# Causal attention: a new interleaving of the four pipeline stages on TensorE, ScalarE and VectorE, with the high/low split of Q and K done one operand at a time

A Trainium2 kernel in raw Bass, reviewed for correctness before it was run.

## The reference

~~~python
import numpy as np
import jax
import jax.numpy as jnp
def _softmax(x, axis=-1):
    return jax.nn.softmax(x, axis=axis)
def _gelu(x):
    return jax.nn.gelu(x, approximate=True)
def _silu(x):
    return jax.nn.silu(x)
def _sigmoid(x):
    return jax.nn.sigmoid(x)
def _layernorm(x, axis=-1, eps=1e-05):
    m = jnp.mean(x, axis=axis, keepdims=True)
    v = jnp.var(x, axis=axis, keepdims=True)
    return (x - m) / jnp.sqrt(v + eps)
def _scatter_add(tgt, idx, src, axis=0):
    return tgt.at[idx].add(src)
def _segment_sum(src, seg, n):
    return jax.ops.segment_sum(src, seg, n)
kernel_name = 'mk_prb_d2_jaxref_r8_509bee'
def setup_inputs(seed: int=0):
    np.random.seed(seed)
    _w = jnp.asarray
    def _L0_attn_setup():
        import jax, jax.numpy as jnp
        import numpy as np
        import math
        B, N, D, H = (1, 512, 128, 16)
        HS = D // H
        NEG_INF = -10000.0
        key = jax.random.key(seed)
        k1, k2, k3, k4, k5 = jax.random.split(key, 5)
        return {'encodings': jax.random.normal(k1, (B, N, D), dtype=jnp.float32), 'attn_W': jax.random.normal(k2, (D, 3 * D), dtype=jnp.float32) * 0.02, 'attn_b': jax.random.normal(k3, (3 * D,), dtype=jnp.float32) * 0.02, 'out_W': jax.random.normal(k4, (D, D), dtype=jnp.float32) * 0.02, 'out_b': jax.random.normal(k5, (D,), dtype=jnp.float32) * 0.02}
    _L0_attn_in = _L0_attn_setup()
    def _L0_ffn_setup():
        import jax, jax.numpy as jnp
        import numpy as np
        TOP_K = 2
        key = jax.random.key(seed)
        ks = jax.random.split(key, 6)
        B, T, D, H, E = (4, 256, 128, 512, 8)
        s = 0.02
        return {'x': jax.random.normal(ks[0], (B, T, D), dtype=jnp.float32), 'Wg': jax.random.normal(ks[1], (E, D), dtype=jnp.float32) * s, 'W1': jax.random.normal(ks[2], (E, H, D), dtype=jnp.float32) * s, 'b1': jax.random.normal(ks[3], (E, H), dtype=jnp.float32) * s, 'W2': jax.random.normal(ks[4], (E, D, H), dtype=jnp.float32) * s, 'b2': jax.random.normal(ks[5], (E, D), dtype=jnp.float32) * s}
    _L0_ffn_in = _L0_ffn_setup()
    def _L1_attn_setup():
        import jax, jax.numpy as jnp
        import numpy as np
        DIM = 128
        key = jax.random.key(seed)
        kx, kw = jax.random.split(key)
        x = jax.random.normal(kx, (4, 256, DIM), dtype=jnp.float32)
        W_qkv = jax.random.normal(kw, (3 * DIM, DIM), dtype=jnp.float32) * DIM ** (-0.5)
        return {'x': x, 'W_qkv': W_qkv}
    _L1_attn_in = _L1_attn_setup()
    def _L1_ffn_setup():
        import jax, jax.numpy as jnp
        import numpy as np
        H = 128
        DFF = 512
        E_ROUTED = 7
        TOP_K = 2
        def _swiglu(flat, gate_w, up_w, down_w):
            g = flat @ gate_w.T
            up = flat @ up_w.T
            return jax.nn.silu(g) * up @ down_w.T
        key = jax.random.key(seed)
        ks = jax.random.split(key, 8)
        s = 0.02
        return {'x': jax.random.normal(ks[0], (4, 256, H), jnp.float32), 'shared_up': jax.random.normal(ks[1], (DFF, H), jnp.float32) * s, 'shared_gate': jax.random.normal(ks[2], (DFF, H), jnp.float32) * s, 'shared_down': jax.random.normal(ks[3], (H, DFF), jnp.float32) * s, 'routed_up': jax.random.normal(ks[4], (E_ROUTED, DFF, H), jnp.float32) * s, 'routed_gate': jax.random.normal(ks[5], (E_ROUTED, DFF, H), jnp.float32) * s, 'routed_down': jax.random.normal(ks[6], (E_ROUTED, H, DFF), jnp.float32) * s, 'router_w': jax.random.normal(ks[7], (E_ROUTED, H), jnp.float32) * 0.02}
    _L1_ffn_in = _L1_ffn_setup()
    _d = {'L0_attn_encodings': _L0_attn_in['encodings'], 'L0_attn_attn_W': _L0_attn_in['attn_W'], 'L0_attn_attn_b': _L0_attn_in['attn_b'], 'L0_attn_out_W': _L0_attn_in['out_W'], 'L0_attn_out_b': _L0_attn_in['out_b'], 'L0_ffn_Wg': _L0_ffn_in['Wg'], 'L0_ffn_W1': _L0_ffn_in['W1'], 'L0_ffn_b1': _L0_ffn_in['b1'], 'L0_ffn_W2': _L0_ffn_in['W2'], 'L0_ffn_b2': _L0_ffn_in['b2'], 'L1_attn_W_qkv': _L1_attn_in['W_qkv'], 'L1_ffn_shared_up': _L1_ffn_in['shared_up'], 'L1_ffn_shared_gate': _L1_ffn_in['shared_gate'], 'L1_ffn_shared_down': _L1_ffn_in['shared_down'], 'L1_ffn_routed_up': _L1_ffn_in['routed_up'], 'L1_ffn_routed_gate': _L1_ffn_in['routed_gate'], 'L1_ffn_routed_down': _L1_ffn_in['routed_down'], 'L1_ffn_router_w': _L1_ffn_in['router_w']}
    _x0 = _d['L0_attn_encodings']
    _d['L0_attn_encodings'] = jax.random.normal(jax.random.fold_in(jax.random.key(seed), 1), (32, 256, 128), dtype=_x0.dtype)
    del _x0
    return _d
def reference(L0_attn_encodings, L0_attn_attn_W, L0_attn_attn_b, L0_attn_out_W, L0_attn_out_b, L0_ffn_Wg, L0_ffn_W1, L0_ffn_b1, L0_ffn_W2, L0_ffn_b2, L1_attn_W_qkv, L1_ffn_shared_up, L1_ffn_shared_gate, L1_ffn_shared_down, L1_ffn_routed_up, L1_ffn_routed_gate, L1_ffn_routed_down, L1_ffn_router_w):
    def _L0_attn_ref(encodings, attn_W, attn_b, out_W, out_b):
        import jax, jax.numpy as jnp
        import numpy as np
        import math
        B, N, D, H = (1, 512, 128, 16)
        HS = D // H
        NEG_INF = -10000.0
        b, n, d = encodings.shape
        qkv = encodings @ attn_W + attn_b
        qkv = qkv.reshape(b, n, H, 3 * HS).transpose(0, 2, 1, 3)
        q, k, v = jnp.split(qkv, 3, axis=-1)
        scores = jnp.einsum('bhki,bhqi->bhkq', k, q) / math.sqrt(HS)
        mask = jnp.arange(n)[:, None] <= jnp.arange(n)[None, :]
        scores = jnp.where(mask, scores, jnp.float32(NEG_INF))
        prob = jax.nn.softmax(scores, axis=2)
        combined = jnp.einsum('bhkq,bhkl->bhql', prob, v)
        out = combined.transpose(0, 2, 1, 3).reshape(b, n, d)
        return out @ out_W + out_b
    def _L0_ffn_ref(x, Wg, W1, b1, W2, b2):
        import jax, jax.numpy as jnp
        import numpy as np
        TOP_K = 2
        B, T, D = x.shape
        N = B * T
        xf = x.reshape(N, D)
        logits = jnp.einsum('nd,ed->ne', xf, Wg)
        top_logits, top_idx = jax.lax.top_k(logits, TOP_K)
        top_w = jax.nn.softmax(top_logits, axis=-1)
        h = jax.nn.gelu(jnp.einsum('nd,ehd->neh', xf, W1) + b1[None], approximate=False)
        all_out = jnp.einsum('neh,edh->ned', h, W2) + b2[None]
        selected = jnp.take_along_axis(all_out, top_idx[:, :, None], axis=1)
        out = jnp.sum(selected * top_w[:, :, None], axis=1)
        return out.reshape(B, T, D)
    def _L1_attn_ref(x, W_qkv):
        import jax, jax.numpy as jnp
        import numpy as np
        DIM = 128
        qkv = jnp.einsum('bnd,ed->bne', x, W_qkv)
        B, N, _ = qkv.shape
        qkv = qkv.reshape(B, N, 3, DIM).transpose(2, 0, 1, 3)
        q, k, v = (qkv[0], qkv[1], qkv[2])
        scale = DIM ** (-0.5)
        attn = jnp.einsum('bnd,bmd->bnm', q * scale, k)
        attn = jax.nn.softmax(attn, axis=-1)
        out = jnp.einsum('bnm,bmd->bnd', attn, v)
        return out
    def _L1_ffn_ref(x, shared_up, shared_gate, shared_down, routed_up, routed_gate, routed_down, router_w):
        import jax, jax.numpy as jnp
        import numpy as np
        H = 128
        DFF = 512
        E_ROUTED = 7
        TOP_K = 2
        def _swiglu(flat, gate_w, up_w, down_w):
            g = flat @ gate_w.T
            up = flat @ up_w.T
            return jax.nn.silu(g) * up @ down_w.T
        orig_shape = x.shape
        flat = x.reshape(-1, H)
        out = _swiglu(flat, shared_gate, shared_up, shared_down)
        logits = flat @ router_w.T
        probs = jax.nn.softmax(logits, axis=-1)
        top_vals, top_idx = jax.lax.top_k(probs, TOP_K)
        top_vals = top_vals / (top_vals.sum(-1, keepdims=True) + 1e-09)
        combine = jnp.sum(jax.nn.one_hot(top_idx, E_ROUTED, dtype=flat.dtype) * top_vals[..., None], axis=1)
        routed = jnp.zeros_like(flat)
        for e in range(E_ROUTED):
            eo = _swiglu(flat, routed_gate[e], routed_up[e], routed_down[e])
            routed = routed + combine[:, e:e + 1] * eo
        return (out + routed).reshape(orig_shape)
    x = L0_attn_encodings
    xn = _layernorm(x, axis=-1)
    x = x + _L0_attn_ref(xn, L0_attn_attn_W, L0_attn_attn_b, L0_attn_out_W, L0_attn_out_b) + _L0_ffn_ref(xn, L0_ffn_Wg, L0_ffn_W1, L0_ffn_b1, L0_ffn_W2, L0_ffn_b2)
    xn = _layernorm(x, axis=-1)
    x = x + _L1_attn_ref(xn, L1_attn_W_qkv) + _L1_ffn_ref(xn, L1_ffn_shared_up, L1_ffn_shared_gate, L1_ffn_shared_down, L1_ffn_routed_up, L1_ffn_routed_gate, L1_ffn_routed_down, L1_ffn_router_w)
    return x
_drawn_inputs = setup_inputs
def setup_inputs(seed=0):
    import zlib
    import numpy as np
    out = dict(_drawn_inputs(seed))
    spreads = {}
    factors = {'L0_attn_attn_W': 6.237,
     'L0_attn_attn_b': 8.0,
     'L0_attn_out_W': 5.272,
     'L0_ffn_b1': 8.0,
     'L0_ffn_b2': 3.639,
     'L1_ffn_shared_up': 4.884,
     'L1_ffn_shared_gate': 4.876,
     'L1_ffn_shared_down': 4.838,
     'L1_ffn_routed_up': 6.899,
     'L1_ffn_routed_gate': 6.948,
     'L1_ffn_routed_down': 6.907,
     'L1_ffn_router_w': 8.0}
    for name, (base, spread) in spreads.items():
        noise = np.random.default_rng([zlib.crc32(name.encode()), seed]).standard_normal(out[name].shape)
        drawn = base * np.exp(spread * noise) if base else spread * noise
        out[name] = jnp.asarray(drawn.astype(out[name].dtype))
    for name, factor in factors.items():
        out[name] = (out[name] * factor).astype(out[name].dtype)
    return out
~~~

## The kernel before

This version passed the check below.

Parts that the change does not touch are left out, as marked.

~~~python
from contextlib import ExitStack
import numpy as np
import concourse.bass as bass
from concourse import mybir
from concourse.alu_op_type import AluOpType as ALU
F32 = mybir.dt.float32
F32R = mybir.dt.float32r
BF16 = mybir.dt.bfloat16
I32 = mybir.dt.int32
ACT = mybir.ActivationFunctionType
AX = mybir.AxisListType
P = 128
D = 128
BATCH, SEQ = 32, 256
TOKENS = BATCH * SEQ
TILES = TOKENS // P
GROUP = 4
GROUPS = TILES // GROUP
H, HS = 16, D // 16
HG, HM = 4, 4
MAX_ROW = 96
HID = 512
CH = HID // P
E0, E1 = 8, 7
TOP = 2
FT = 256
NT0, NT1 = ((TOP * TOKENS + e * (FT - 1)) // FT for e in (E0, E1))
ROWS = FT * (NT0 + 1)
ZEROED = 16 * P
NEG = -1.0e30
EPS = 1e-5
C_ID, C_TRI, C_ONE, C_MB, C_RM, C_REV, C_TB = 0, 128, 256, 384, 512, 520, 528
C_ALL = C_TB + NT0
# ... lines 34 to 45 left out
def half_selectors():
    sel = np.zeros((P, 2, 2, HG, P), np.float32)
    for which, low_part in enumerate((2, 1)):
        for part in range(3):
            for g in range(HG):
                for n in range(HM * HS):
                    sel[HM * HS * g + n, which, int(part == low_part), g, 32 * part + n] = 1.0
    return sel.reshape(P, -1)
class Routing:
    def __init__(self, ctx, nc, name, experts, tiles):
        sb = lambda n, s, d: ctx.enter_context(nc.sbuf_tensor(f"{name}_{n}", s, d))
# ... lines 57 to 63 left out
def norm_and_route(nc, layer, x, xn, xnT, const, const_bf, gateT, routing, gated_softmax, background,
                   x_in=None, const_loaded=None, const_bf_set=None, results=None):
    E = routing.experts
    ident = const[:, C_ID:C_ID + P]
    with ExitStack() as ctx:
        sb = lambda n, s, d=F32: ctx.enter_context(nc.sbuf_tensor(f"{layer}_{n}", s, d))
        pb = lambda n, s, d=F32: ctx.enter_context(nc.psum_tensor(f"{layer}_{n}", s, d))
        sem = lambda n: ctx.enter_context(nc.semaphore(f"{layer}_{n}"))
# ... lines 72 to 111 left out
        def _(dve):
# ... lines 113 to 129 left out
            def moments(g, i):
# ... lines 131 to 135 left out
                nc.vector.tensor_tensor(mean[i][:], m_even, m_odd, ALU.add)
                nc.vector.tensor_tensor(dmean[i][:], m_even, m_odd, ALU.subtract).then_inc(moments_ready, 1)
                nc.vector.tensor_tensor(var[i][:], q_even, q_odd, ALU.add).then_inc(moments_ready, 1)
                dve.wait_ge(moments_ready, 5 * g + 3)
# ... lines 140 to 143 left out
            def inverse_root(g, i):
# ... lines 145 to 151 left out
                for n, op in enumerate(ops):
                    op().then_inc(stats_ready, 1)
                    if n + 1 < len(ops):
                        dve.wait_ge(stats_ready, 6 * g + n + 1)
            def step(g, i, turn, stages):
                if 0 in stages:
                    take_group(g, i, turn)
                if 1 in stages:
                    inverse_root(g - 1, 1 - i)
                if 0 in stages:
                    moments(g, i)
                if 3 in stages:
                    dve.wait_ge(logit_ready, g - 2)
                    nc.vector.tensor_copy(logits[:, bass.ds(GROUP * (g - 3), GROUP), :], logit_ps[1 - i][:]).then_inc(logit_read, 1)
# ... lines 166 to 181 left out
            if gated_softmax:
                chained(nc.vector.tensor_tensor(base[:], logits[:], wide(top1), ALU.subtract))
                nc.vector.tensor_tensor(t1[:], top2[:], top1[:], ALU.subtract).then_inc(exp_asked, 1)
                dve.wait_ge(exp_ready, 1)
                chained(nc.vector.reduce_sum(t2[:], score[:], AX.X))
# ... lines 187 to 193 left out
            else:
                nc.vector.tensor_tensor(t1[:], top2[:], top1[:], ALU.subtract).then_inc(exp_asked, 1)
                dve.wait_ge(exp_ready, 1)
                chained(nc.vector.tensor_scalar(t2[:], t1[:], 1.0, None, ALU.add))
# ... lines 198 to 210 left out
            chained(nc.vector.tensor_tensor_scan(ends[:], const[:, C_ONE:C_ONE + E], padded[:], 0.0, ALU.mult, ALU.add))
            chained(nc.vector.tensor_tensor(starts[:], ends[:], padded[:], ALU.subtract))
            chained(nc.vector.tensor_tensor(upto[:], upto[:], here, ALU.subtract))
            chained(nc.vector.tensor_tensor(upto[:], upto[:], before, ALU.add))
            chained(nc.vector.tensor_tensor(base[:], upto[:], starts[:].unsqueeze(1).to_broadcast([P, TILES, E]), ALU.add))
# ... lines 216 to 227 left out
        def _(sp):
            def step(g, i, turn, stages):
                if 1 in stages:
                    sp.wait_ge(xn_ready, g)
                    sp.dma_start(xn[:, bass.ds(GROUP * (g - 1), GROUP), :], xn_now[1 - i][:]).then_inc(xn_kept[1 - i], 16)
                if 2 in stages:
                    sp.wait_ge(xnT_ready, g - 1)
                    sp.dma_start(xnT[:, bass.ds(GROUP * P * (g - 2), GROUP * P)], xnT_now[i][:]).then_inc(xnT_kept[i], 16)
# ... lines 236 to 262 left out
        def _(act):
# ... lines 264 to 271 left out
            def take_turned(g, i, turn):
# ... lines 273 to 275 left out
                nc.scalar.activation(xnT_now[i][:], turned[i][:], ACT.Copy).then_inc(xnT_ready, 1)
            def step(g, i, turn, stages):
                if 0 in stages:
                    act.wait_ge(var_ready, g + 1)
                    wait(act, stats_ready, 6 * (g - 1))
                    nc.scalar.activation(root[i][:], var[i][:], ACT.Sqrt).then_inc(root_ready, 1)
                if 1 in stages:
                    normalise(g - 1, 1 - i, turn - 1 + i)
                if 2 in stages:
                    take_turned(g - 2, i, turn - 1)
            steps(act, step)
# ... lines 287 to 291 left out
        def _(pe):
# ... lines 293 to 298 left out
            def score_experts(g, i):
# ... lines 300 to 304 left out
                last.then_inc(logit_ready, 1)
            def step(g, i, turn, stages):
                if 1 in stages:
                    turn_group(g - 1, 1 - i)
                if 2 in stages:
                    score_experts(g - 2, i)
            if const_loaded is not None:
# ... lines 312 to 319 left out
START = 16
UNROLL = 6
NY = 3
# ... lines 323 to 347 left out
def expert_tiles(nc, layer, tiles, const, packs, gated, routed, rows_in, rows_out, routing, x=None, xnT=None, out=None):
    ident = const[:, C_ID:C_ID + P]
    W = pack_cols(gated)
    S = FT // P
    with ExitStack() as ctx:
        sb = lambda n, s, d=F32: ctx.enter_context(nc.sbuf_tensor(f"{layer}_{n}", s, d))
        pb = lambda n, s, d=F32: ctx.enter_context(nc.psum_tensor(f"{layer}_{n}", s, d))
        sem = lambda n: ctx.enter_context(nc.semaphore(f"{layer}_{n}"))
# ... lines 356 to 558 left out
def causal_attention(nc, x, xnT, const, const_bf, w_q, w_k, w_v, b_qk, b_v, w_out, b_out, selectors, scatter,
# ... lines 560 to 563 left out
    with ExitStack() as ctx:
        sb = lambda n, s, d=F32: ctx.enter_context(nc.sbuf_tensor(f"att_{n}", s, d))
        pb = lambda n, s, d=F32: ctx.enter_context(nc.psum_tensor(f"att_{n}", s, d))
        sem = lambda n: ctx.enter_context(nc.semaphore(f"att_{n}"))
        select = sb("select", [P, 2, 2, HG, P], F32R)
        xT = [sb(f"xT{i}", [P, SEQ]) for i in range(2)]
        full = sb("full", [P, 2, SEQ])
        high, low = (sb(n, [P, 2, SEQ], F32R) for n in ("high", "low"))
        q_rows = [sb(f"q_rows{i}", [P, HG, SEQ], F32R) for i in range(2)]
        k_rows = sb("k_rows", [P, HG, SEQ])
# ... lines 574 to 588 left out
        xT_in = [sem(f"xT_in{i}") for i in range(2)]
        qk_filled, qk_biased, high_set, halves, stack_q, stack_k, q_ready, k_kept, k_ready, v_filled, v_ready = (
            sem(n) for n in ("qk_filled", "qk_biased", "high_set", "halves", "stack_q", "stack_k", "q_ready", "k_kept",
                             "k_ready", "v_filled", "v_ready"))
        s_ready, max_ready, minus_high, minus_ready, max_turned, rows_ready = (
# ... lines 594 to 616 left out
        def _(pe):
            def project_qk(s, p):
                pe.wait_ge(xT_in[p], 8 * (s - p) + 16)
                wait(pe, rows_ready, 2 * s - 3)
                wait(pe, q_ready, 2 * s)
                for which, w in enumerate((w_q, w_k)):
                    last = nc.tensor.matmul(bank_m[0][:, which * SEQ:(which + 1) * SEQ], w[:], xT[p][:],
                                            start=(which == 0), stop=(which == 1), skip_group_check=True)
                last.then_inc(qk_filled, 1)
            def stack(s, which, half):
                if half == 0:
                    pe.wait_ge(halves, 2 * s + 1 + which)
                    if which == 1:
                        wait(pe, v_ready, s)
                else:
                    pe.wait_ge((q_ready, k_kept)[which], 2 * s + 1)
                for g in range(2):
                    for n, part in enumerate((high, low)):
                        last = nc.tensor.matmul(bank_m[which][:, g * SEQ:(g + 1) * SEQ], select[:, which, n, 2 * half + g, :],
                                                part[:, which, :], start=(g + n == 0), stop=(g + n == 2), skip_group_check=True)
                last.then_inc((stack_q, stack_k)[which], 1)
            def project_v(s, p):
                wait(pe, rows_ready, 2 * s)
                pe.wait_ge(k_kept, 2 * s + 2)
                for t in range(2):
                    last = nc.tensor.matmul(bank_m[1][:, t * D:(t + 1) * D], xT[p][:, t * P:(t + 1) * P], w_v[:],
                                            start=(t == 0), stop=(t == 1), skip_group_check=True)
                last.then_inc(v_filled, 1)
            def scores(s, p, first, end):
                for u in range(first, end):
                    g, t, pair = u // 4, u // 2 % 2, u % 2
                    if u % 8 == 0:
                        pe.wait_ge(q_ready, 2 * s + u // 8 + 1)
                        pe.wait_ge(k_ready, 2 * HM * s + HM * (u // 8 + 1))
                    bank = bank_s[u % 2]
                    wait(pe, max_ready, 16 * s + (u - 1))
                    for k in range(2):
                        nc.tensor.matmul(bank[:, k, :], q_rows[p][:, g, t * P:(t + 1) * P], k_member[p][:, g, 2 * pair + k, :],
                                         start=(k == 0), stop=False, skip_group_check=True)
                    nc.tensor.matmul(bank[:, :, t * P:(t + 1) * P], ident_bf, causal,
                                     start=False, stop=True, skip_group_check=True).then_inc(s_ready, 1)
            def turn_maxima(s, half, stages):
                pe.wait_ge(minus_ready, s + 1)
                if "A" in stages:
                    pe.wait_ge((q_ready, k_kept)[half], 2 * s + 4)
                elif half == 0:
                    pe.wait_ge(rows_ready, 2 * s - 1)
                else:
                    pe.wait_ge(v_ready, s + 1)
                for g in range(2):
                    for t in range(2):
                        last = nc.tensor.matmul(bank_m[half][MAX_ROW:MAX_ROW + 2 * HM, g * SEQ + t * P:g * SEQ + (t + 1) * P],
                                                minus_max[:, t, 2 * half + g, :, :].rearrange("p a m -> p (a m)"), ident_bf,
                                                start=(g + t == 0), stop=(g + t == 2), skip_group_check=True)
                last.then_inc(max_turned, 1)
            def shifted(s, p, g, pair):
                n = 2 * g + pair
                if n == 0:
                    pe.wait_ge(rows_ready, 2 * s + 1)
                if n == 4:
                    pe.wait_ge(rows_ready, 2 * s + 2)
                wait(pe, exp_a, 8 * s + n - 1)
                for k in range(2):
                    last = nc.tensor.matmul(bank_a[pair][:, k, :], k_member[p][:, g, 2 * pair + k, 0:P], q_rows[p][:, g, :],
                                            start=(k == 0), stop=(k == 1), skip_group_check=True)
                last.then_inc(a_ready, 1)
                wait(pe, exp_b, 8 * s + n)
                for k in range(2):
                    last = nc.tensor.matmul(bank_b[:, k, :], k_member[p][:, g, 2 * pair + k, P:2 * P], q_rows[p][:, g, :],
                                            start=(k == 0), stop=(k == 1), skip_group_check=True)
                last.then_inc(b_ready, 1)
            def weigh(s, p, g):
                pe.wait_ge(probs_ready, 8 * s + 2 * g + 2)
                if g == 0:
                    wait(pe, out_taken, s)
                if g == 2:
                    pe.wait_ge(oT_ready, 2 * s + 1)
                at = (g % 2) * SEQ
                for m in range(HM):
                    nc.tensor.matmul(bank_m[2][32 * m:32 * m + 32, at:at + SEQ], v_ones[p][:, 0, HM * g + m, :], probs_a[g % 2][:, m, :],
                                     start=True, stop=False, skip_group_check=True)
                for m in range(HM):
                    last = nc.tensor.matmul(bank_m[2][32 * m:32 * m + 32, at + P:at + SEQ], v_ones[p][:, 1, HM * g + m, :],
                                            probs_b[g % 2][:, m, :], start=False, stop=True, skip_group_check=True)
                last.then_inc(weighed, 1)
            def turn_back(s, t):
                pe.wait_ge(oT_ready, 2 * s + 2)
                if t == 1:
                    pe.wait_ge(otok_ready, 2 * s + 1)
                for g in range(HG):
                    last = nc.tensor.transpose(bank_m[2][:, g * P:(g + 1) * P], oT[:, g, t * P:(t + 1) * P], ident)
                last.then_inc(back_filled, 1)
            def to_columns(s):
                pe.wait_ge(otok_ready, 2 * s + 2)
                for t in range(2):
                    last = nc.tensor.transpose(bank_m[2][:, t * P:(t + 1) * P], o_tok[t][:].rearrange("p h d -> p (h d)"), ident)
                last.then_inc(cols_filled, 1)
            def project_out(s):
                pe.wait_ge(cols_ready, s + 1)
                for t in range(2):
                    last = nc.tensor.matmul(bank_m[2][:, t * D:(t + 1) * D], o_cols[:, t * P:(t + 1) * P], w_out[:],
                                            start=(t == 0), stop=(t == 1), skip_group_check=True)
                last.then_inc(out_filled, 1)
            def step(t, p, stages):
                a, b, c, d = (t - i for i in range(4))
                A, B, C, D_ = (n in stages for n in "ABCD")
                q = 1 - p
                if B: scores(b, q, 0, 2)
                if D_: turn_back(d, 0)
                if A: project_qk(a, p)
                if B: scores(b, q, 2, 3)
                if C: shifted(c, p, 0, 0)
                if B: scores(b, q, 3, 4)
                if D_: turn_back(d, 1)
                if C: shifted(c, p, 0, 1)
                if B: scores(b, q, 4, 5)
                if B: project_v(b, q)
                if D_: to_columns(d)
                if B: scores(b, q, 5, 6)
                if C: shifted(c, p, 1, 0)
                if B: scores(b, q, 6, 7)
                if D_: project_out(d)
                if C: shifted(c, p, 1, 1)
                if B: scores(b, q, 7, 8)
                if A: stack(a, 0, 0)
                if C: weigh(c, p, 0)
                if B: scores(b, q, 8, 9)
                if A: stack(a, 1, 0)
                if C: shifted(c, p, 2, 0)
                if B: scores(b, q, 9, 10)
                if C: weigh(c, p, 1)
                if B: scores(b, q, 10, 11)
                if C: shifted(c, p, 2, 1)
                if B: scores(b, q, 11, 12)
                if C: shifted(c, p, 3, 0)
                if B: scores(b, q, 12, 13)
                if A: stack(a, 0, 1)
                if B: scores(b, q, 13, 14)
                if C: shifted(c, p, 3, 1)
                if B: scores(b, q, 14, 15)
                if A: stack(a, 1, 1)
                if B: scores(b, q, 15, 16)
                if C: weigh(c, p, 2)
                if C: weigh(c, p, 3)
                for half in range(2):
                    if B: turn_maxima(b, half, stages)
            pe.wait_ge(constants_set, 1)
            steps(pe, step)
        @block.sync
        def _(sp):
            def load(s, p):
                wait(sp, v_filled, s - 1)
                sp.dma_start(xT[p][:], xnT[:, bass.ds(s * SEQ, SEQ)]).then_inc(xT_in[p], 16)
            for s in range(2):
                load(s, s)
            with sp.Fori(0, BATCH // 2 - 1) as r:
                for p in range(2):
                    load(2 * r + (2 + p), p)
            for p in range(2):
                sp.wait_ge(xT_in[p], 8 * BATCH)
        @block.scalar
        def _(act):
            def add_bias(s):
                act.wait_ge(qk_filled, s + 1)
                wait(act, halves, 2 * s)
                for which in range(2):
                    nc.scalar.activation(full[:, which, :], bank_m[0][:, which * SEQ:(which + 1) * SEQ], ACT.Identity,
                                         bias=b_qk[:, which:which + 1]).then_inc(qk_biased, 1)
            def keep_k(s, half):
                act.wait_ge(stack_k, 2 * s + half + 1)
                wait(act, k_ready, 2 * HM * s - HM + HM * half)
                nc.scalar.activation(k_rows[:, 2 * half:2 * half + 2, :], bank_m[1][:].rearrange("p (g q) -> p g q", g=2),
                                     ACT.Identity, bias=const[:, C_RM + HM:C_RM + HM + 1]).then_inc(k_kept, 1)
            def exponentials(s, g, pair):
                n = 2 * g + pair
                act.wait_ge(a_ready, 8 * s + n + 1)
                wait(act, weighed, 4 * s + (g - 1))
                two = slice(2 * pair, 2 * pair + 2)
                nc.scalar.activation(probs_a[g % 2][:, two, :], bank_a[pair][:], ACT.Exp, scale=HS ** -0.5).then_inc(exp_a, 1)
                act.wait_ge(b_ready, 8 * s + n + 1)
                nc.scalar.activation(probs_b[g % 2][:, two, :], bank_b[:, :, P:2 * P], ACT.Exp, scale=HS ** -0.5).then_inc(exp_b, 1)
            def keep_maxima(s, p, half):
                act.wait_ge(max_turned, 2 * s + half + 1)
                at = slice(MAX_ROW, MAX_ROW + 2 * HM)
                nc.scalar.activation(q_rows[p][at, 2 * half:2 * half + 2, :], bank_m[half][at, :].rearrange("p (g q) -> p g q", g=2),
                                     ACT.Copy).then_inc(rows_ready, 1)
            def keep_oT(s, half):
                act.wait_ge(weighed, 4 * s + 2 * half + 2)
                nc.scalar.activation(oT[:, 2 * half:2 * half + 2, :], bank_m[2][:].rearrange("p (g q) -> p g q", g=2),
                                     ACT.Copy).then_inc(oT_ready, 1)
            def keep_cols(s):
                act.wait_ge(cols_filled, s + 1)
                nc.scalar.activation(o_cols[:], bank_m[2][:, 0:SEQ], ACT.Copy).then_inc(cols_ready, 1)
            def step(t, p, stages):
                a, b, c, d = (t - i for i in range(4))
                A, B, C, D_ = (n in stages for n in "ABCD")
                q = 1 - p
                if A: add_bias(a)
                if C: exponentials(c, 0, 0)
                if C: exponentials(c, 0, 1)
                if D_: keep_cols(d)
                if C: exponentials(c, 1, 0)
                if C: exponentials(c, 1, 1)
                if A: keep_k(a, 0)
                if C: exponentials(c, 2, 0)
                if C: keep_oT(c, 0)
                if C: exponentials(c, 2, 1)
                if C: exponentials(c, 3, 0)
                if C: exponentials(c, 3, 1)
                if A: keep_k(a, 1)
                if C: keep_oT(c, 1)
                for half in range(2):
                    if B: keep_maxima(b, q, half)
            steps(act, step)
        @block.vector
        def _(dve):
            def split(s):
                for which in range(2):
                    dve.wait_ge(qk_biased, 2 * s + which + 1)
                    wait(dve, (stack_q, stack_k)[which], 2 * s)
                    nc.vector.tensor_copy(high[:, which, :], full[:, which, :]).then_inc(high_set, 1)
                for which in range(2):
                    dve.wait_ge(high_set, 2 * s + which + 1)
                    nc.vector.tensor_tensor(low[:, which, :], full[:, which, :], high[:, which, :].bitcast(F32),
                                            ALU.subtract).then_inc(halves, 1)
            def keep_q(s, p, half):
                dve.wait_ge(stack_q, 2 * s + half + 1)
                wait(dve, b_ready, 8 * s - 12 + 4 * half)
                nc.vector.tensor_copy(q_rows[p][:, 2 * half:2 * half + 2, :],
                                      bank_m[0][:].rearrange("p (g q) -> p g q", g=2)).then_inc(q_ready, 1)
            def keep_v(s, p):
                dve.wait_ge(v_filled, s + 1)
                wait(dve, weighed, 4 * s - 4)
                nc.vector.tensor_tensor(v_ones[p][:, :, :, 0:HS], bank_m[1][:, 0:2 * D].rearrange("p (t h d) -> p t h d", t=2, h=H),
                                        b_v[:].rearrange("p (h d) -> p h d", h=H).unsqueeze(1).to_broadcast([P, 2, H, HS]),
                                        ALU.add).then_inc(v_ready, 1)
            def reduce(s, first, end):
                for u in range(first, end):
                    t, h = u // 2 % 2, HM * (u // 4) + 2 * (u % 2)
                    dve.wait_ge(s_ready, 16 * s + u + 1)
                    nc.vector.reduce_max(maxima[:, t, h:h + 2], bank_s[u % 2][:, :, 0:(t + 1) * P], AX.X).then_inc(max_ready, 1)
            def split_maxima(s):
                dve.wait_ge(max_ready, 16 * (s + 1))
                wait(dve, max_turned, 2 * s)
                high, low = (minus_max[:, :, :, a, :].rearrange("p t g m -> p (t g) m") for a in range(2))
                src = maxima[:].rearrange("p t (g m) -> p (t g) m", m=HM)
                nc.vector.tensor_scalar(high, src, -1.0, None, ALU.mult).then_inc(minus_high, 1)
                dve.wait_ge(minus_high, s + 1)
                nc.vector.scalar_tensor_tensor(low, src, -1.0, high, ALU.mult, ALU.subtract).then_inc(minus_ready, 1)
            def normalise(s, t):
                dve.wait_ge(back_filled, 2 * s + t + 1)
                heads = bank_m[2][:].rearrange("p (h c) -> p h c", c=32)
                nc.vector.reciprocal(inv[:], heads[:, :, HS]).then_inc(inv_ready, 1)
                dve.wait_ge(inv_ready, 2 * s + t + 1)
                nc.vector.tensor_tensor(o_tok[t][:], heads[:, :, 0:HS], inv[:].unsqueeze(2).to_broadcast([P, H, HS]),
                                        ALU.mult).then_inc(otok_ready, 1)
            def add_out(s):
                dve.wait_ge(out_filled, s + 1)
                nc.vector.tensor_tensor(with_bias[:], bank_m[2][:, 0:2 * D].rearrange("p (t d) -> p t d", t=2),
                                        b_out[:].unsqueeze(1).to_broadcast([P, 2, D]), ALU.add).then_inc(out_taken, 1)
                dve.wait_ge(out_taken, s + 1)
                at = x[:, bass.ds(2 * s, 2), :]
                nc.vector.tensor_tensor(at, at, with_bias[:], ALU.add).then_inc(x_added, 1)
            def step(t, p, stages):
                a, b, c, d = (t - i for i in range(4))
                A, B, C, D_ = (n in stages for n in "ABCD")
                q = 1 - p
                if B: reduce(b, 0, 2)
                if D_: normalise(d, 0)
                if A: split(a)
                if B: reduce(b, 2, 4)
                if D_: normalise(d, 1)
                if B: reduce(b, 4, 5)
                if B: keep_v(b, q)
                if B: reduce(b, 5, 7)
                if D_: add_out(d)
                if B: reduce(b, 7, 8)
                if A: keep_q(a, p, 0)
                if B: reduce(b, 8, 13)
                if A: keep_q(a, p, 1)
                if B: reduce(b, 13, 16)
                if B: split_maxima(b)
            for p in range(2):
                nc.vector.memset(v_ones[p][:], 0.0)
            nc.vector.tensor_copy(select[:].rearrange("p a b g r -> p (a b g r)"), selectors[:]).then_inc(zero_set, 1)
            dve.wait_ge(zero_set, 1)
            for p in range(2):
                last = nc.vector.memset(v_ones[p][:, :, :, HS:HS + 1], 1.0)
            last.then_inc(constants_set, 1)
            dve.wait_ge(constants_set, 1)
            steps(dve, step)
        @block.gpsimd
        def _(pool):
            def member_keys(s, half):
                of = slice(2 * half, 2 * half + 2)
                pool.wait_ge(k_kept, 2 * s + half + 1)
                wait(pool, b_ready, 8 * s - 12 + 4 * half)
                for m in range(HM):
                    nc.gpsimd.tensor_scalar(k_member[s % 2][:, of, m, :], k_rows[:, of, :],
                                            const[:, C_RM + m:C_RM + m + 1], 1.0, ALU.mult, ALU.mult).then_inc(k_ready, 1)
            def keep_causal(s, g):
                for ready, block_of in ((exp_a, probs_a[g % 2][:, :, 0:P]), (exp_b, probs_b[g % 2][:])):
                    pool.wait_ge(ready, 8 * s + 2 * g + 2)
                    nc.gpsimd.affine_select(out=block_of, in_=block_of, pattern=[[0, HM], [1, P]], compare_op=ALU.is_ge,
                                            fill=0.0, base=0, channel_multiplier=-1).then_inc(probs_ready, 1)
            for t in range(BATCH + 2):
                for half in range(2):
                    if t > 1:
                        keep_causal(t - 2, 2 * half)
                        keep_causal(t - 2, 2 * half + 1)
                    if t < BATCH:
                        member_keys(t, half)
                if t < BATCH:
                    scatter(pool, 2 * t, 2 * t + 2)
            scattered_all(pool)
def attention(nc, x, xnT, const, w_q, w_k, w_v, scatter, scattered_all):
    ident = const[:, C_ID:C_ID + P]
    with ExitStack() as ctx:
        sb = lambda n, s, d=F32: ctx.enter_context(nc.sbuf_tensor(f"att1_{n}", s, d))
        pb = lambda n, s, d=F32: ctx.enter_context(nc.psum_tensor(f"att1_{n}", s, d))
        sem = lambda n: ctx.enter_context(nc.semaphore(f"att1_{n}"))
        xT = [sb(f"xT{i}", [P, SEQ]) for i in range(2)]
        qT, kT = sb("qT", [P, SEQ]), sb("kT", [P, SEQ])
        v = [sb(f"v{i}", [P, 2, D]) for i in range(2)]
        top = sb("top", [P, 2])
        minus_top = [sb(f"minus_top{i}", [P, 2]) for i in range(2)]
        total = [sb(f"total{i}", [P, 2]) for i in range(2)]
        inv = sb("inv", [P, 2])
        probs = [sb(f"probs{i}", [P, 2, SEQ]) for i in range(2)]
        probsT = sb("probsT", [P, 2, 2, P])
        qk_ps, v_ps, turned, o_ps = pb("qk_ps", [P, 2, SEQ]), pb("v_ps", [P, 2, D]), pb("turned", [P, 2, 2, P]), pb("o_ps", [P, 2, D])
        s_ps = [pb(f"s_ps{i}", [P, 2, SEQ]) for i in range(2)]
        xT_in = [sem(f"xT_in{i}") for i in range(2)]
        names = ("qk_ready", "qk_taken", "v_ready", "v_taken", "s_ready", "top_ready", "minus_ready", "probs_ready",
                 "turned_ready", "probsT_ready", "o_ready", "inv_ready", "x_added")
        (qk_ready, qk_taken, v_ready, v_taken, s_ready, top_ready, minus_ready, probs_ready,
         turned_ready, probsT_ready, o_ready, inv_ready, x_added) = (sem(n) for n in names)
        block = ctx.enter_context(nc.Block())
        def wait(eng, semaphore, value):
            if not isinstance(value, int) or value > 0:
                eng.wait_ge(semaphore, value)
        def steps(eng, new, old, both):
            new(0, 0)
            both(1, 1)
            with eng.Fori(0, BATCH // 2 - 1) as r:
                both(2 * r + 2, 0)
                both(2 * r + 3, 1)
            old(BATCH - 1, 1)
        @block.tensor
        def _(pe):
            def project(s, p):
                pe.wait_ge(xT_in[p], 8 * (s - p) + 16)
                wait(pe, qk_taken, 2 * s)
                for which, w in enumerate((w_q, w_k)):
                    last = nc.tensor.matmul(qk_ps[:, which, :], w[:], xT[p][:], start=(which == 0), stop=(which == 1),
                                            skip_group_check=True)
                last.then_inc(qk_ready, 1)
            def project_v(s, p):
                wait(pe, v_taken, s)
                for t in range(2):
                    last = nc.tensor.matmul(v_ps[:, t, :], xT[p][:, t * P:(t + 1) * P], w_v[:], start=(t == 0), stop=(t == 1),
                                            skip_group_check=True)
                last.then_inc(v_ready, 1)
            def scores(s, p):
                pe.wait_ge(qk_taken, 2 * s + 2)
                wait(pe, probs_ready, 2 * s - 2)
# ... lines 983 to 986 left out
            def turn(s, p):
# ... lines 988 to 992 left out
                last.then_inc(turned_ready, 1)
            def weigh(s, p):
                pe.wait_ge(probsT_ready, s + 1)
                pe.wait_ge(v_taken, s + 1)
# ... lines 997 to 1001 left out
            def new(s, p):
                project(s, p)
                project_v(s, p)
                scores(s, p)
            def old(s, p):
                turn(s, p)
                weigh(s, p)
            def both(s, p):
                project(s, p)
                turn(s - 1, 1 - p)
                project_v(s, p)
                scores(s, p)
                weigh(s - 1, 1 - p)
            steps(pe, new, old, both)
        @block.sync
# ... lines 1017 to 1028 left out
        def _(act):
            def take_qk(s):
# ... lines 1031 to 1033 left out
                nc.scalar.activation(kT[:], qk_ps[:, 1, :], ACT.Copy).then_inc(qk_taken, 1)
            def exponentials(s, p):
                act.wait_ge(minus_ready, s + 1)
                wait(act, turned_ready, s - 1)
# ... lines 1038 to 1045 left out
            def new(s, p):
                take_qk(s)
                exponentials(s, p)
            def old(s, p):
                take_turned(s)
            def both(s, p):
                take_qk(s)
                take_turned(s - 1)
                exponentials(s, p)
            steps(act, new, old, both)
        @block.vector
# ... lines 1057 to 1091 left out
def program(nc, x_in, constants, gate0, gate1, att0, att1, packs0, packs1, out):
    rows_in, rows_out = (nc.dram_tensor(n, [rows, D], F32, kind="Internal").ap() for n, rows in (("rows_in", ROWS), ("rows_out", FT * NT0)))
    with ExitStack() as ctx:
        def sb(name, shape, dt=F32):
            return ctx.enter_context(nc.sbuf_tensor(name, shape, dt))
# ... lines 1097 to 1101 left out
        const_in, const_bf_set, zero_set, rows_zeroed = (
            ctx.enter_context(nc.semaphore(n)) for n in ("const_in", "const_bf_set", "zero_set", "rows_zeroed"))
        att_in, scattered = ([ctx.enter_context(nc.semaphore(f"{n}{l}")) for l in range(2)] for n in ("att_in", "scattered"))
# ... lines 1105 to 1115 left out
        with ExitStack() as layer:
            parts = [layer.enter_context(nc.sbuf_tensor(f"att0_w{i}", list(a.shape), F32)) for i, a in enumerate(att0)]
            with nc.sbuf_tensor("zero", [P, ZEROED], F32) as zero:
# ... lines 1119 to 1132 left out
        with ExitStack() as layer:
            parts = [layer.enter_context(nc.sbuf_tensor(f"att1_w{i}", list(a.shape), F32)) for i, a in enumerate(att1)]
# ... lines 1135 to 1140 left out
def kernel(L0_attn_encodings, L0_attn_attn_W, L0_attn_attn_b, L0_attn_out_W, L0_attn_out_b, L0_ffn_Wg, L0_ffn_W1, L0_ffn_b1,
# ... lines 1142 to 1155 left out
    E = E0
# ... lines 1157 to 1168 left out
    ap = {n: nc.dram_tensor(f"in_{n}", a.shape, mybir.dt.from_np(a.dtype), kind="ExternalInput").ap() for n, a in arrays.items()}
    out = nc.dram_tensor("out", [TOKENS, D], F32, kind="ExternalOutput").ap()
# ... lines 1171 to 1175 left out
~~~

## The change

The four-stage software pipeline of the causal attention (project, score, exponentiate and weigh, write out) is rescheduled so that the `shifted` matmuls and their exponentials start earlier and `weigh` spreads more evenly through a step. ScalarE's `exponentials` move ahead of `keep_cols`, `keep_k` and `keep_oT` to match. On VectorE, `split` takes one operand per call, so that Q's high and low halves are finished sooner and a score reduction fits between the Q and K parts. The arithmetic, buffers and semaphores stay as they were.

~~~diff
--- before.py
+++ after.py
@@ -723,44 +723,41 @@
                 q = 1 - p
                 if B: scores(b, q, 0, 2)
                 if D_: turn_back(d, 0)
                 if A: project_qk(a, p)
-                if B: scores(b, q, 2, 3)
                 if C: shifted(c, p, 0, 0)
-                if B: scores(b, q, 3, 4)
+                if B: scores(b, q, 2, 4)
                 if D_: turn_back(d, 1)
                 if C: shifted(c, p, 0, 1)
                 if B: scores(b, q, 4, 5)
                 if B: project_v(b, q)
+                if C: shifted(c, p, 1, 0)
+                if B: scores(b, q, 5, 6)
                 if D_: to_columns(d)
-                if B: scores(b, q, 5, 6)
-                if C: shifted(c, p, 1, 0)
                 if B: scores(b, q, 6, 7)
+                if C: shifted(c, p, 1, 1)
                 if D_: project_out(d)
-                if C: shifted(c, p, 1, 1)
+                if C: weigh(c, p, 0)
                 if B: scores(b, q, 7, 8)
+                if C: shifted(c, p, 2, 0)
+                if B: scores(b, q, 8, 9)
                 if A: stack(a, 0, 0)
-                if C: weigh(c, p, 0)
-                if B: scores(b, q, 8, 9)
                 if A: stack(a, 1, 0)
-                if C: shifted(c, p, 2, 0)
+                if C: shifted(c, p, 2, 1)
                 if B: scores(b, q, 9, 10)
                 if C: weigh(c, p, 1)
-                if B: scores(b, q, 10, 11)
-                if C: shifted(c, p, 2, 1)
-                if B: scores(b, q, 11, 12)
                 if C: shifted(c, p, 3, 0)
+                if B: scores(b, q, 10, 12)
+                if C: shifted(c, p, 3, 1)
                 if B: scores(b, q, 12, 13)
                 if A: stack(a, 0, 1)
                 if B: scores(b, q, 13, 14)
-                if C: shifted(c, p, 3, 1)
-                if B: scores(b, q, 14, 15)
+                if C: weigh(c, p, 2)
+                if B: scores(b, q, 14, 16)
                 if A: stack(a, 1, 1)
-                if B: scores(b, q, 15, 16)
-                if C: weigh(c, p, 2)
                 if C: weigh(c, p, 3)
-                for half in range(2):
-                    if B: turn_maxima(b, half, stages)
+                if B: turn_maxima(b, 0, stages)
+                if B: turn_maxima(b, 1, stages)
             pe.wait_ge(constants_set, 1)
             steps(pe, step)
         @block.sync
         def _(sp):
@@ -813,33 +810,31 @@
                 q = 1 - p
                 if A: add_bias(a)
                 if C: exponentials(c, 0, 0)
                 if C: exponentials(c, 0, 1)
+                if C: exponentials(c, 1, 0)
                 if D_: keep_cols(d)
-                if C: exponentials(c, 1, 0)
                 if C: exponentials(c, 1, 1)
+                if C: exponentials(c, 2, 0)
                 if A: keep_k(a, 0)
-                if C: exponentials(c, 2, 0)
+                if C: exponentials(c, 2, 1)
                 if C: keep_oT(c, 0)
-                if C: exponentials(c, 2, 1)
                 if C: exponentials(c, 3, 0)
                 if C: exponentials(c, 3, 1)
                 if A: keep_k(a, 1)
                 if C: keep_oT(c, 1)
-                for half in range(2):
-                    if B: keep_maxima(b, q, half)
+                if B: keep_maxima(b, q, 0)
+                if B: keep_maxima(b, q, 1)
             steps(act, step)
         @block.vector
         def _(dve):
-            def split(s):
-                for which in range(2):
-                    dve.wait_ge(qk_biased, 2 * s + which + 1)
-                    wait(dve, (stack_q, stack_k)[which], 2 * s)
-                    nc.vector.tensor_copy(high[:, which, :], full[:, which, :]).then_inc(high_set, 1)
-                for which in range(2):
-                    dve.wait_ge(high_set, 2 * s + which + 1)
-                    nc.vector.tensor_tensor(low[:, which, :], full[:, which, :], high[:, which, :].bitcast(F32),
-                                            ALU.subtract).then_inc(halves, 1)
+            def split(s, which):
+                dve.wait_ge(qk_biased, 2 * s + which + 1)
+                wait(dve, (stack_q, stack_k)[which], 2 * s)
+                nc.vector.tensor_copy(high[:, which, :], full[:, which, :]).then_inc(high_set, 1)
+                dve.wait_ge(high_set, 2 * s + which + 1)
+                nc.vector.tensor_tensor(low[:, which, :], full[:, which, :], high[:, which, :].bitcast(F32),
+                                        ALU.subtract).then_inc(halves, 1)
             def keep_q(s, p, half):
                 dve.wait_ge(stack_q, 2 * s + half + 1)
                 wait(dve, b_ready, 8 * s - 12 + 4 * half)
                 nc.vector.tensor_copy(q_rows[p][:, 2 * half:2 * half + 2, :],
@@ -882,18 +877,20 @@
                 A, B, C, D_ = (n in stages for n in "ABCD")
                 q = 1 - p
                 if B: reduce(b, 0, 2)
                 if D_: normalise(d, 0)
-                if A: split(a)
-                if B: reduce(b, 2, 4)
+                if B: reduce(b, 2, 3)
+                if A: split(a, 0)
+                if B: reduce(b, 3, 4)
+                if A: split(a, 1)
                 if D_: normalise(d, 1)
                 if B: reduce(b, 4, 5)
                 if B: keep_v(b, q)
                 if B: reduce(b, 5, 7)
                 if D_: add_out(d)
-                if B: reduce(b, 7, 8)
+                if B: reduce(b, 7, 9)
                 if A: keep_q(a, p, 0)
-                if B: reduce(b, 8, 13)
+                if B: reduce(b, 9, 13)
                 if A: keep_q(a, p, 1)
                 if B: reduce(b, 13, 16)
                 if B: split_maxima(b)
             for p in range(2):
~~~

## The check

The check is the build for the chip, then a run in the instruction-level simulator with its race detector on. The run must end, and the outputs must be finite and agree with the reference within bounds. The ways it can end:

A. it passes
B. a data race: two accesses to the same memory (SBUF, PSUM or DRAM) that nothing orders, a PSUM bank conflict among them
C. a semaphore race: a wait that different increments can meet, or an increment or clear that is not ordered with a wait and can change what the wait sees
D. deadlock or hang: instructions wait on each other for ever, whether the build finds the cycle, the simulator stops, or the run times out
E. NaN or inf turns up in an output or on the way
F. wrong values: finite, but they differ from the reference by more than the check allows
G. a read of memory that was never written or still holds another tile's data, or an access out of bounds
H. the build refuses the kernel: no space, an operand or instruction that the hardware rules do not allow, or a check of the builder such as low-precision accumulation
I. the chip stops the program with an error

## The review, before the run

**Deadlock, full step (A, B, C, D).** Each wait was followed in the new order.
- `scores` u waits for `reduce` u-2, and no VectorE item ahead of that reduction needs a later PE item.
- `shifted` n needs `exp_b >= 8s+n`. Exponential (2,0) needs `weighed >= 4c+1`, and `weigh(c,0)` now precedes `shifted(c,2,1)`. Exponential (3,0) follows `keep_oT(c,0)`, which needs `weighed >= 4c+2`; `weigh(c,1)` precedes `shifted(c,3,1)`.
- `exponentials(c,2,1)` now follows `keep_k(a,0)`, which needs `stack(a,1,0)`. That is issued before `shifted(c,2,1)`.
- `weigh(c,0)` needs `out_taken >= c`. `project_out(d)` is ahead of it, and `add_out(d)` needs only reductions up to 6, whose scores are already issued.
- `weigh(c,2)` needs Pool's `keep_causal(c,2)` behind `member_keys(a,0)`, which needs `k_kept >= 2a+1` and `b_ready >= 8c+4`. Both come earlier.
- `keep_q(a,1)` needs `stack(a,0,1)` and all eight `b_ready` of c. Both are issued before scores 13.

No cycle was found.

**bank_m[2].** The order is `turn_back`, `normalise`, `to_columns`, `keep_cols`, `project_out`, `add_out`, `weigh`, `keep_oT`. Every handover still has its own wait. Safe.

**bank_m[1].** `stack(a,1,0)` waits for `v_ready >= a`; `project_v` waits for `k_kept >= 2b+2`. Safe.

**probs, q_rows, k_member, v_ones.** The `weighed` and `b_ready` thresholds are unchanged and match the reuse distance. Safe.

**Counts.** `high_set`, `halves` and `qk_biased` still rise by two per sequence, each from one engine. No semaphore gains a second incrementer.

**bank_m[0] between `add_bias` and `stack(s,0,0)`: least trusted.** `project_qk` puts Q in columns 0–255 and K in columns 256–511 of this one bank. `add_bias` reads them with two activations, each incrementing `qk_biased`. `stack(s,0,0)` then rewrites all 512 columns, and its only guard is `pe.wait_ge(halves, 2 * s + 1 + which)`, that is, `halves >= 2s+1`.

Before the change, `split` made both high copies first, so VectorE had passed `qk_biased >= 2s+2` before the first `halves` increment. `halves >= 2s+1` therefore proved that both ScalarE reads were finished.

Now `split(s, 0)` waits only for `qk_biased >= 2s+1`, makes high and low for Q, and increments `halves`. The second activation, still reading columns 256–511, is no longer covered.

From t = 1 on, the reductions cover it indirectly. `scores(b, q, 8, 9)` precedes the stack on PE and waits for `max_ready >= 16b+7`, so `reduce` 6 is done. VectorE runs `split(a,1)`, with its wait for `qk_biased >= 2a+2`, before `reduce` 4.

At t = 0 sequence b is -1, so only stage A runs. PE goes straight from `project_qk(0)` to `stack(0,0,0)` and waits for `halves >= 1`. The chain behind it is the first activation (`qk_biased` = 1), then high, then low. Nothing orders the second activation's read of `bank_m[0][:, SEQ:2*SEQ]` before the stack's writes to the same columns.

By rough timing the read probably ends first, since two VectorE operations intervene. Values would then be right, but no semaphore enforces it, and an ordering-based detector would report it. The Trainium skill's page "PSUM — Partial Sum Buffer" states that TensorE and ScalarE on the same bank and quadrant need semaphore ordering, even at disjoint columns.

The hidden `steps` helper was not seen. The `"A" in stages` tests and the zero thresholds passed to `wait` imply a first step with A alone.

**high, low, full.** `split` still waits for the previous stacks (`stack_q` or `stack_k` at 2s). `add_bias` waits for `halves >= 2s`, covering both operands. Safe.

**Numerics, shapes, initialisation.** The operations and access patterns are the same, and scores 0–15 and reductions 0–15 each run exactly once per sequence.

A 0.14, B 0.78, C 0.02, D 0.03, E 0.005, F 0.01, G 0.005, H 0.005, I 0.005.

Forecast: B.

## The result

The version failed with a data race.

~~~text
PsumBankConflict: PSUM bank conflict (core 0): PE WRITE(att_bank_m0) and the earlier Activation READ(att_bank_m0) both use PSUM bank 5, partitions 0-31, and nothing orders them: the earlier instruction is Activation instruction #99 and engine PE is only synchronized with Activation instructions through #98. Two engines may not access one 2048-byte PSUM bank within the same 32-partition quadrant at the same time, reads included and whether or not their bytes overlap (here partitions 0-127 on Activation and 0-127 on PE): the bank is one single-ported RAM per partition and the hardware does not arbitrate. On trn2 the NEFF runs to completion and NRT reports TRAINIUM_NC_ERROR_TYPE_PSUM_COLLISION (NRT_EXEC_COMPLETED_WITH_ERR, code 1004), a colliding read can return corrupted data and a colliding Activation or DVE write is mostly dropped; measured for every pairing of a PE write, an Activation read or write and a DVE read or write in one block, clean across quadrants and across banks. Order the two with a semaphore wait, or put them on different banks. (neuron-cc's scheduler fences such pairs, in a pass concourse does not run; Tile serializes the accesses to each PSUM bank.)
Prior Instruction I-2394 : ACT Activation out=[dt.float32@att_full_set+256:[[512, 128], [1, 256]]] in=[dt.float32@att_bank_m0_set+256:[[512, 128], [1, 256]], dt.float32@att0_w3_set+1:[[2, 128], [1, 1]], 1, 0] func=ActivationFunctionType.Identity  update:S[att_qk_biased]++1
Current Instruction I-907 :  PE Matmult wait:S[att_halves]>=1 out=[dt.float32@att_bank_m0_set:[[512, 128], [1, 256]]] in=[dt.float32r@att_high_set:[[512, 128], [1, 256]], dt.float32r@att_select_set:[[2048, 128], [1, 128]]] start_tensor_calc=True stop_tensor_calc=False tile_size=(128, 128) tile_position=(0, 0) 
~~~

## The repair

A later version passed the same check. Against the failing version:

~~~diff
--- before.py
+++ after.py
@@ -619,19 +619,19 @@
                 pe.wait_ge(xT_in[p], 8 * (s - p) + 16)
                 wait(pe, rows_ready, 2 * s - 3)
                 wait(pe, q_ready, 2 * s)
                 for which, w in enumerate((w_q, w_k)):
                     last = nc.tensor.matmul(bank_m[0][:, which * SEQ:(which + 1) * SEQ], w[:], xT[p][:],
                                             start=(which == 0), stop=(which == 1), skip_group_check=True)
                 last.then_inc(qk_filled, 1)
             def stack(s, which, half):
                 if half == 0:
-                    pe.wait_ge(halves, 2 * s + 1 + which)
+                    pe.wait_ge(halves, 2 * s + 2)
                     if which == 1:
                         wait(pe, v_ready, s)
                 else:
                     pe.wait_ge((q_ready, k_kept)[which], 2 * s + 1)
                 for g in range(2):
                     for n, part in enumerate((high, low)):
                         last = nc.tensor.matmul(bank_m[which][:, g * SEQ:(g + 1) * SEQ], select[:, which, n, 2 * half + g, :],
                                                 part[:, which, :], start=(g + n == 0), stop=(g + n == 2), skip_group_check=True)
                 last.then_inc((stack_q, stack_k)[which], 1)
~~~

## Why

**The fault.** It comes from the new body of `split`, together with a wait on PE that was left as it was. In `project_qk` both projections go into one PSUM bank: Q into columns 0–255 of `bank_m[0]`, K into columns 256–511. `add_bias` empties that bank with two ScalarE activations, one per `which`, each ending in `.then_inc(qk_biased, 1)`. After that, `stack(s, 0, 0)` writes the same bank again, behind `pe.wait_ge(halves, 2 * s + 1 + which)`.

PE never waits on `qk_biased` itself. At the first `stack`, its only knowledge of ScalarE's reads comes through VectorE, so it depends on what VectorE had waited for when it incremented `halves`.

- **Before the change.** `split` ran its first loop for both operands, and so passed `qk_biased >= 2s + 2`, before the second loop made the first `halves` increment. `halves >= 2s + 1` therefore implied that both reads of the bank were finished.
- **After the change.** `split(s, 0)` waits for `qk_biased >= 2s + 1`, makes high and low for Q, and increments `halves` at once. `halves >= 2s + 1` now covers only the first read.

**How the message comes about.** PE's matmul carries `wait:S[att_halves]>=1`. The wait value `2 * s + 1 + which` is 1 only for s = 0 and which = 0, so this is the first sequence. ScalarE cannot be ahead at `add_bias(1)`, because that needs `qk_filled >= 2`, which PE has not reached.

The earlier instruction reads `att_bank_m0_set+256` and updates `att_qk_biased`, so it is the second activation, the K half. The tool says PE is synchronized with ScalarE only through #98 and the read is #99. That fits the chain: first activation, high copy, low subtraction, `halves` = 1, matmul.

The matmul writes columns 0–255 while the read covers 256–511. The bytes do not overlap, but bank and partitions do, and that is enough for the conflict.

**Why the first sequence.** In the first step only stage A runs, so nothing else orders PE's stack after the second read. In later steps `scores(b, q, 8, 9)` stands before the stack on PE and waits for `max_ready >= 16b + 7`. VectorE reaches that count only after `split(a, 1)`, which waits for the second read. By the code those steps are ordered; no run shown tests them separately.

**The repair.** One line changes: `pe.wait_ge(halves, 2 * s + 2)`. The second `halves` increment comes from `split(s, 1)`, which has passed `qk_biased >= 2s + 2`. PE is thus ordered after both reads. For `which == 1` the old value was already `2s + 2`, so only the Q stack is affected.

This is a cure: it restores the ordering that the old loop order gave. Its cost by the code falls on the first step: there the Q stack now waits for the whole of K's split, K's low subtraction included, which the old order did not ask for. In steps with stage B, `scores(b, q, 8, 9)` already holds PE until after `split(a, 1)`, so the larger count adds no later wait there.

**What has no part in it.** With stage A alone, the PE order (`project_qk` and four `stack` calls) and the ScalarE order (`add_bias` and two `keep_k` calls) are the same before and after. The moved `shifted`, `weigh`, `exponentials` and `keep_*` calls and the unrolled `for half` loops did not cause this report, and the repair leaves them alone.

**Not settled.** Nothing shown tells whether the two instructions overlapped in time, or whether values would have been wrong. The failing run reports a missing order only.

## On a chip

The Trainium skill's "PSUM — Partial Sum Buffer" says a TensorE write meeting a ScalarE read in one bank and quadrant raises a collision error and can spoil the read, even at disjoint columns; here that could corrupt part of the first sequence's K. Whether the two would truly meet is not shown: two VectorE operations stand between the first read and the matmul, and the exposed case by the code is only the first step.

## The review in hindsight

The review was right. The deciding step was asking what `halves >= 2s+1` proves now that `split` handles one operand per call: "The second activation, still reading columns 256–511, is no longer covered." It then separated the steps by number, finding later ones covered through `max_ready >= 16b+7` and the first one bare. The wait value 1 in the tool's message confirms that step.

Its phrase about the stack's "writes to the same columns" holds for the stack's g = 1 matmuls, which write columns 256–511. The reported matmul is an earlier one, the first of the stack, and writes columns 0–255, disjoint from the read at 256–511. The reported conflict is over the bank, a rule the review also cited. Its remark that the read "probably ends first" is an estimate that no run shown confirms or refutes.

## What to carry to other kernels

A wait on one engine often stands for facts about a third engine, through what the middle engine waited for before its increment. When a loop is split or its operations interleaved, work out again what each intermediate count of its semaphore proves, for every waiter that the diff leaves untouched. Check the first and last pipeline steps separately, because stages absent there may be what supplied the ordering elsewhere. For PSUM, count every other engine's access to the bank and quadrant, reads and writes alike, not just accesses to the columns being written.
